# A change to a kernel

A Trainium2 kernel in Tile. Each change is traced through the code before it is run; then its result is given, and at the end why.

## The inputs

From the reference program:

~~~python
kernel_name = 'mk_macaron_d2_jaxref_r8_bc55f7'
~~~

The reference program's inputs, by name, type and shape:

~~~text
L0_attn_x: float32 [8, 512, 128]
L0_attn_Wq: float32 [1024, 128]
L0_attn_Wk: float32 [1024, 128]
L0_attn_Wv: float32 [1024, 128]
L0_attn_Wo: float32 [128, 1024]
L0_attn_bo: float32 [128]
L0_ffn_w_gate: float32 [352, 128]
L0_ffn_w_up: float32 [352, 128]
L0_ffn_w_down: float32 [128, 352]
L1_attn_w_qkv: float32 [6, 128, 384]
L1_attn_w_out: float32 [6, 128, 128]
L1_attn_b_out: float32 [6, 128]
L1_attn_gamma: float32 [6, 128]
L1_attn_beta: float32 [6, 128]
L1_ffn_Wg: float32 [8, 128]
L1_ffn_W1: float32 [8, 256, 128]
L1_ffn_W2: float32 [8, 256, 128]
L1_ffn_W3: float32 [8, 128, 256]
~~~

## The kernel

This version passes the check below.

~~~python
from contextlib import ExitStack
import concourse.bass as bass
from concourse import mybir
from concourse._compat import with_exitstack
from concourse.masks import make_identity
F32 = mybir.dt.float32
I32 = mybir.dt.int32
AF = mybir.ActivationFunctionType
ALU = mybir.AluOpType
AX = mybir.AxisListType
PSUM = bass.MemoryType.PSUM
P = 128
D = 128
NB = 8
TT = 512
NC = TT // P
GT = 4
HEADS, DH = 16, 64
NPAIR = HEADS // 2
FI = 352
FK = [(0, 128), (128, 128), (256, 96)]
BLOCK = 16
E = 8
HID = 256
DEPTH = 6
EPS = 1e-5
EXP_BITS = 0x7F800000
MAGIC = 1.5 * 2.0**22
TOWARD_ZERO = 1.0 - 2.0**-23
@with_exitstack
def macaron_kernel(
    ctx: ExitStack,
    tc,
    x_in: bass.AP,
    wqT: bass.AP,
    wkT: bass.AP,
    wvT: bass.AP,
    woT: bass.AP,
    bo: bass.AP,
    w_gate: bass.AP,
    w_up: bass.AP,
    w_down: bass.AP,
    w_qkv: bass.AP,
    w_vT: bass.AP,
    w_out: bass.AP,
    b_out: bass.AP,
    gammaT: bass.AP,
    betaT: bass.AP,
    wgT: bass.AP,
    w1T: bass.AP,
    w2T: bass.AP,
    w3T: bass.AP,
    out: bass.AP,
):
    nc = tc.nc
    const = ctx.enter_context(tc.tile_pool(name="const", bufs=1))
    stat = ctx.enter_context(tc.tile_pool(name="stat", bufs=2))
    norm = ctx.enter_context(tc.tile_pool(name="norm", bufs=3))
    route = ctx.enter_context(tc.tile_pool(name="route", bufs=2))
    misc = ctx.enter_context(tc.tile_pool(name="misc", bufs=1, space=PSUM))
    ident = const.tile([P, P], F32, name="ident")
    make_identity(nc, ident)
    eps = const.tile([P, 1], F32, name="eps")
    nc.vector.memset(eps, EPS)
    idx8 = const.tile([P, E], F32, name="idx8")
    for e in range(E):
        nc.vector.memset(idx8[:, e : e + 1], float(e - E))
    xs = []
    for t in range(NB):
        xt = const.tile([P, NC, D], F32, name=f"x{t}", tag=f"x{t}")
        xs.append(xt)
    def load_x(t):
        nc.sync.dma_start(xs[t], x_in[t].rearrange("(c p) d -> p c d", p=P))
    load_x(0)
    NW = 3 * P + 3 * P + FI
    wraw = const.tile([P, NW], F32, name="wraw")
    nc.vector.memset(wraw[:, 2 * P : 3 * P], 0.0)
    nc.vector.memset(wraw[:, 5 * P : 6 * P], 0.0)
    for i, w in enumerate((w_gate, w_up)):
        for r, (k0, kn) in enumerate(FK):
            col = (3 * i + r) * P
            nc.scalar.dma_start(wraw[:kn, col : col + P], w[k0 : k0 + kn, :])
    nc.scalar.dma_start(wraw[:, 6 * P :], w_down)
    for t in range(1, NB):
        load_x(t)
    def load(name, shape, src, engine):
        w = const.tile(shape, F32, name=name, tag=name)
        engine.dma_start(w, src)
        return w
    wq_sb = load("wq_sb", [P, HEADS * DH], wqT, nc.sync)
    wk_sb = load("wk_sb", [P, HEADS * DH], wkT, nc.sync)
    wv_sb = load("wv_sb", [P, HEADS * DH], wvT, nc.sync)
    wo_sb = load("wo_sb", [P, NPAIR, D], woT.rearrange("(k p) m -> p k m", p=P), nc.sync)
    bo_sb = load("bo_sb", [P, D], bo.partition_broadcast(P), nc.sync)
    wg_sb = load("wg_sb", [P, E], wgT, nc.sync)
    w1_sb = load("w1_sb", [P, E, HID], w1T, nc.sync)
    w2_sb = load("w2_sb", [P, E, HID], w2T, nc.sync)
    w3_sb = load(
        "w3_sb", [P, E, HID // P, D], w3T.rearrange("e (k p) d -> p e k d", p=P), nc.sync
    )
    wqkv_sb = load("wqkv_sb", [P, DEPTH, 2 * D], w_qkv[:, :, : 2 * D].rearrange("l d c -> d l c"), nc.sync)
    wvT_sb = load("wvT_sb", [P, DEPTH, D], w_vT.rearrange("l d c -> d l c"), nc.sync)
    wout_sb = load("wout_sb", [P, DEPTH, D], w_out.rearrange("l d c -> d l c"), nc.sync)
    bout_sb = load("bout_sb", [P, DEPTH, D], b_out.partition_broadcast(P), nc.sync)
    gamma_sb = load("gamma_sb", [P, DEPTH], gammaT, nc.sync)
    beta_sb = load("beta_sb", [P, DEPTH], betaT, nc.sync)
    def ln_stats(tiles):
        n = len(tiles) * NC
        st = stat.tile([P, n, 6], F32, name="st", tag="st")
        mv = stat.tile([P, n, 2], F32, name="mv", tag="mv", bufs=3)
        for i, xt in enumerate(tiles):
            for c in range(NC):
                nc.vector.bn_stats(st[:, i * NC + c, :], xt[:, c, :])
        for i in range(n):
            nc.vector.bn_aggr(mv[:, i, :], st[:, i, :])
        sd = stat.tile([P, n], F32, name="sd", tag="sd")
        nc.scalar.activation(sd, mv[:, :, 1], AF.Sqrt, bias=eps)
        rstd = stat.tile([P, n], F32, name="rstd", tag="rstd", bufs=3)
        nc.vector.reciprocal(rstd, sd)
        return mv, rstd
    def ln_apply(dst, xt, stats, i):
        mv, rstd = stats
        for c in range(NC):
            k = i * NC + c
            nc.vector.tensor_scalar(
                dst[:, c, :], xt[:, c, :], mv[:, k, 0:1], rstd[:, k : k + 1],
                ALU.subtract, ALU.mult,
            )
    def transpose4(src, name):
        ps = misc.tile([P, TT], F32, name=name, tag="misc")
        for c in range(NC):
            nc.tensor.transpose(ps[:, c * P : (c + 1) * P], src[:, c, :], ident)
        return ps
    def ln_transposed(dst, xt, stats, i):
        xh = norm.tile([P, NC, D], F32, name="xh", tag="xh")
        ln_apply(xh, xt, stats, i)
        ps = transpose4(xh, "xhT")
        nc.scalar.copy(dst, ps)
    def quantize(pool, src, tag, n):
        nb = n // BLOCK
        bc = [P, nb, BLOCK]
        def blocks(t):
            return t.rearrange("p (n k) -> p n k", k=BLOCK)
        sc = pool.tile([P, nb], F32, name=f"{tag}_sc", tag=f"{tag}_sc")
        nc.vector.tensor_reduce(sc, blocks(src), AX.X, ALU.max, apply_absolute_value=True)
        nc.vector.tensor_scalar(sc, sc, 1.0 / 6.0, 1e-12, ALU.mult, ALU.max)
        rs = pool.tile([P, nb], F32, name=f"{tag}_rs", tag=f"{tag}_rs")
        nc.vector.reciprocal(rs, sc)
        xn = pool.tile([P, n], F32, name=f"{tag}_xn", tag=f"{tag}_xn")
        nc.vector.tensor_tensor(blocks(xn), blocks(src), rs[:, :, None].to_broadcast(bc), ALU.mult)
        mg = pool.tile([P, n], F32, name=f"{tag}_mg", tag=f"{tag}_mg")
        nc.vector.tensor_scalar(
            mg.bitcast(I32), xn.bitcast(I32), EXP_BITS, None, ALU.bitwise_and
        )
        nc.vector.tensor_scalar(mg, mg, 1.0, MAGIC, ALU.max, ALU.mult)
        nc.vector.scalar_tensor_tensor(xn, xn, TOWARD_ZERO, mg, ALU.mult, ALU.add)
        nc.vector.tensor_tensor(xn, xn, mg, ALU.subtract)
        xq = pool.tile([P, n], F32, name=f"{tag}_xq", tag=f"{tag}_xq")
        nc.gpsimd.tensor_tensor(blocks(xq), blocks(xn), sc[:, :, None].to_broadcast(bc), ALU.mult)
        return xq
    wgu = const.tile([P, 2, FI], F32, name="wgu")
    wdn = const.tile([P, 3, D], F32, name="wdn")
    with tc.tile_pool(name="wq4", bufs=1) as wpool:
        wq4 = quantize(wpool, wraw, "w4", NW)
        for i in range(2):
            ps = misc.tile([P, TT], F32, name="wT", tag="misc")
            for r, (k0, kn) in enumerate(FK):
                col = (3 * i + r) * P
                nc.tensor.transpose(
                    ps[:, k0 : k0 + kn], wq4[:kn, col : col + P], ident[:kn, :kn]
                )
            nc.scalar.copy(wgu[:, i, :], ps[:, :FI])
        ps = misc.tile([P, TT], F32, name="wdT", tag="misc")
        for r, (k0, kn) in enumerate(FK):
            nc.tensor.transpose(
                ps[:kn, r * D : (r + 1) * D], wq4[:, 6 * P + k0 : 6 * P + k0 + kn], ident
            )
        nc.scalar.copy(wdn[:, 0:2, :].rearrange("p r d -> p (r d)"), ps[:, : 2 * D])
        nc.scalar.copy(wdn[:96, 2, :], ps[:96, 2 * D : 3 * D])
    def ffn4(ph):
        with tc.tile_pool(name=f"f{ph}_sb", bufs=2) as sb, tc.tile_pool(
            name=f"f{ph}_gu", bufs=2, space=PSUM
        ) as ps_gu, tc.tile_pool(name=f"f{ph}_t", bufs=3, space=PSUM) as ps_t:
            stats = {}
            def hidden(t):
                if t % GT == 0:
                    stats[t // GT] = ln_stats(xs[t : t + GT])
                xh = norm.tile([P, NC, D], F32, name="xh", tag="xh")
                ln_apply(xh, xs[t], stats[t // GT], t % GT)
                xq = quantize(sb, xh.rearrange("p c d -> p (c d)"), "x4", NC * D)
                pst = ps_t.tile([P, TT], F32, name="xqT_ps", tag="t")
                for c in range(NC):
                    nc.tensor.transpose(
                        pst[:, c * P : (c + 1) * P], xq[:, c * D : (c + 1) * D], ident
                    )
                xqT = sb.tile([P, TT], F32, name="xqT", tag="xqT")
                nc.scalar.copy(xqT, pst)
                h = sb.tile([P, NC, FI], F32, name="h", tag="h")
                for c in range(NC):
                    pg = ps_gu.tile([P, FI], F32, name="pg", tag="pg")
                    pu = ps_gu.tile([P, FI], F32, name="pu", tag="pu")
                    lhsT = xqT[:, c * P : (c + 1) * P]
                    nc.tensor.matmul(pg, lhsT, wgu[:, 0, :], start=True, stop=True)
                    nc.tensor.matmul(pu, lhsT, wgu[:, 1, :], start=True, stop=True)
                    sg = sb.tile([P, FI], F32, name="sg", tag="sg")
                    nc.scalar.activation(sg, pg, AF.Silu)
                    nc.vector.tensor_tensor(h[:, c, :], sg, pu, ALU.mult)
                return h
            def down(t, h):
                hq = quantize(sb, h.rearrange("p c f -> p (c f)"), "h4", NC * FI)
                hqT = sb.tile([P, 3, TT], F32, name="hqT", tag="hqT")
                for r, (k0, kn) in enumerate(FK):
                    pst = ps_t.tile([P, TT], F32, name="hqT_ps", tag="t")
                    for c in range(NC):
                        nc.tensor.transpose(
                            pst[:kn, c * P : (c + 1) * P],
                            hq[:, c * FI + k0 : c * FI + k0 + kn],
                            ident,
                        )
                    nc.scalar.copy(hqT[:kn, r, :], pst[:kn, :])
                py = ps_t.tile([P, NC, D], F32, name="py", tag="t")
                for c in range(NC):
                    for r, (k0, kn) in enumerate(FK):
                        nc.tensor.matmul(
                            py[:, c, :],
                            hqT[:kn, r, c * P : (c + 1) * P],
                            wdn[:kn, r, :],
                            start=(r == 0),
                            stop=(r == 2),
                        )
                nc.vector.scalar_tensor_tensor(xs[t], py, 0.5, xs[t], ALU.mult, ALU.add)
            h = hidden(0)
            for t in range(NB):
                ahead = hidden(t + 1) if t + 1 < NB else None
                down(t, h)
                h = ahead
    def attention():
        scale = DH**-0.5
        with tc.tile_pool(name="a_sb", bufs=2) as sb, tc.tile_pool(
            name="a_sc", bufs=2, space=PSUM
        ) as ps_s, tc.tile_pool(name="a_pt", bufs=2, space=PSUM) as ps_p, tc.tile_pool(
            name="a_o", bufs=1, space=PSUM
        ) as ps_o:
            stats, hTs, oTs = {}, {}, {}
            qTs, kTs, vs, pos, sums, rs = {}, {}, {}, {}, {}, {}
            probs, probsT = {}, {}
            NPT = NB * NPAIR
            def prepare(b):
                if b % GT == 0:
                    stats[b // GT] = ln_stats(xs[b : b + GT])
                hTs[b] = sb.tile([P, TT], F32, name="hT", tag="hT")
                ln_transposed(hTs[b], xs[b], stats[b // GT], b % GT)
                nc.gpsimd.tensor_tensor(
                    xs[b], xs[b], bo_sb[:, None, :].to_broadcast([P, NC, D]), ALU.add
                )
                oTs[b] = sb.tile([P, NPAIR, TT], F32, name="oT", tag="oT")
            def cols(g):
                return slice(g % NPAIR * P, (g % NPAIR + 1) * P)
            def project_q(g):
                ps = misc.tile([P, TT], F32, name="pq", tag="misc")
                nc.tensor.matmul(ps, wq_sb[:, cols(g)], hTs[g // NPAIR], start=True, stop=True)
                qTs[g] = sb.tile([P, TT], F32, name="qT", tag="qT")
                nc.scalar.mul(qTs[g], ps, scale)
            def project_k(g):
                ps = misc.tile([P, TT], F32, name="pk", tag="misc")
                nc.tensor.matmul(ps, wk_sb[:, cols(g)], hTs[g // NPAIR], start=True, stop=True)
                kTs[g] = sb.tile([P, TT], F32, name="kT", tag="kT")
                nc.scalar.copy(kTs[g], ps)
            def project_v(g):
                ps = misc.tile([P, NC, P], F32, name="pv", tag="misc")
                hT = hTs[g // NPAIR]
                for c in range(NC):
                    nc.tensor.matmul(
                        ps[:, c, :], hT[:, c * P : (c + 1) * P], wv_sb[:, cols(g)],
                        start=True, stop=True,
                    )
                vs[g] = sb.tile([P, NC, P], F32, name="v", tag="v", bufs=3)
                nc.scalar.copy(vs[g], ps)
            def scores(g, c):
                if c == 0:
                    sums[g] = sb.tile([P, NC * 2], F32, name="sums", tag="sums")
                ps = ps_s.tile([P, 2, TT], F32, name="pS", tag="pS")
                for j in range(2):
                    rows = slice(j * DH, (j + 1) * DH)
                    nc.tensor.matmul(
                        ps[:, j, :], qTs[g][rows, c * P : (c + 1) * P], kTs[g][rows, :],
                        start=True, stop=True,
                    )
                probs[g, c] = ps
            def softmax(g, c):
                ps = probs[g, c]
                nmax = sb.tile([P, 2], F32, name="nmax", tag="nmax", bufs=4)
                nc.vector.tensor_reduce(nmax, ps, AX.X, ALU.max, negate=True)
                pe = sb.tile([P, 2, TT], F32, name="pe", tag="pe", bufs=3)
                for j in range(2):
                    nc.scalar.activation(
                        pe[:, j, :], ps[:, j, :], AF.Exp, bias=nmax[:, j : j + 1],
                        accum_out=sums[g][:, 2 * c + j : 2 * c + j + 1],
                    )
                probs[g, c] = pe
            def transposes(g, c):
                half = c // 2
                if c % 2 == 0:
                    probsT[g, half] = sb.tile([P, 2, NC, 2 * P], F32, name="aT", tag="aT", bufs=4)
                pe = probs.pop((g, c))
                for j in range(2):
                    ps = ps_p.tile([P, NC, P], F32, name="pT", tag="pT")
                    for k in range(NC):
                        nc.tensor.transpose(ps[:, k, :], pe[:, j, k * P : (k + 1) * P], ident)
                    dst = probsT[g, half][:, j, :, c % 2 * P : (c % 2 + 1) * P]
                    if j == 1 and c == 3:
                        nc.scalar.copy(dst, ps)
                    else:
                        nc.vector.tensor_copy(dst, ps)
            def times_v(g, half):
                if half == 0:
                    pos[g] = ps_o.tile([P, TT], F32, name="po", tag="po")
                aT = probsT.pop((g, half))
                for k in range(NC):
                    for j in range(2):
                        rows = slice(j * DH, (j + 1) * DH)
                        nc.tensor.matmul(
                            pos[g][rows, half * 2 * P : (half + 1) * 2 * P],
                            vs[g][:, k, rows], aT[:, j, k, :],
                            start=(k == 0), stop=(k == NC - 1),
                        )
            def spread(g):
                rsum = sb.tile([P, NC * 2], F32, name="rsum", tag="rsum")
                nc.vector.tensor_scalar(rsum, sums.pop(g), 1e-10, None, ALU.add)
                nc.vector.reciprocal(rsum, rsum)
                wide = sb.tile([P, NC, P], F32, name="wide", tag="wide", bufs=1)
                nc.gpsimd.tensor_copy(
                    wide.rearrange("p c (j d) -> p (c j) d", d=DH),
                    rsum[:, :, None].to_broadcast([P, NC * 2, DH]),
                )
                ps = transpose4(wide, "pr")
                rs[g] = sb.tile([P, TT], F32, name="r", tag="r", bufs=1)
                nc.scalar.copy(rs[g], ps)
            def finish(g):
                b, pr = divmod(g, NPAIR)
                nc.vector.tensor_tensor(oTs[b][:, pr, :], pos.pop(g), rs.pop(g), ALU.mult)
            def project_out(b):
                py = misc.tile([P, NC, D], F32, name="py", tag="misc")
                for c in range(NC):
                    for k in range(NPAIR):
                        nc.tensor.matmul(
                            py[:, c, :], oTs[b][:, k, c * P : (c + 1) * P], wo_sb[:, k, :],
                            start=(k == 0), stop=(k == NPAIR - 1),
                        )
                nc.vector.tensor_tensor(xs[b], py, xs[b], ALU.add)
            prepare(0)
            project_q(0)
            project_k(0)
            project_v(0)
            pe_order = ExitStack()
            pe_order.enter_context(tc.manual_schedule(engines={mybir.EngineType.PE}))
            for g in range(NPT + 1):
                new, old, nxt = g < NPT, g > 0, g + 1 < NPT
                if new:
                    scores(g, 0)
                    scores(g, 1)
                    softmax(g, 0)
                    softmax(g, 1)
                if nxt:
                    project_q(g + 1)
                if old:
                    transposes(g - 1, 2)
                    times_v(g - 1, 0)
                    transposes(g - 1, 3)
                if nxt:
                    project_k(g + 1)
                if new:
                    scores(g, 2)
                    scores(g, 3)
                    softmax(g, 2)
                    softmax(g, 3)
                if old:
                    spread(g - 1)
                if new:
                    transposes(g, 0)
                if old:
                    times_v(g - 1, 1)
                    finish(g - 1)
                if new:
                    transposes(g, 1)
                if nxt:
                    project_v(g + 1)
                if old and g % NPAIR == 0:
                    project_out(g // NPAIR - 1)
                if g % NPAIR == NPAIR - 3 and g // NPAIR + 1 < NB:
                    prepare(g // NPAIR + 1)
            pe_order.close()
    def first_max(G, n, m, oh):
        bc = [P, n, E]
        idx = idx8[:, None, :].to_broadcast(bc)
        nc.vector.tensor_reduce(m, G, AX.X, ALU.max)
        nc.vector.tensor_tensor(oh, G, m[:, :, None].to_broadcast(bc), ALU.is_equal)
        nc.vector.tensor_tensor(oh, oh, idx, ALU.mult)
        first = route.tile([P, n], F32, name="first", tag="first")
        nc.vector.tensor_reduce(first, oh, AX.X, ALU.min)
        nc.vector.tensor_tensor(oh, idx, first[:, :, None].to_broadcast(bc), ALU.is_equal)
    def moe_route(tiles):
        n = len(tiles) * NC
        bc = [P, n, E]
        stats = ln_stats(tiles)
        hT = route.tile([P, len(tiles), TT], F32, name="mhT", tag="mhT")
        for i, xt in enumerate(tiles):
            ln_transposed(hT[:, i, :], xt, stats, i)
        pg = misc.tile([P, n, E], F32, name="pgate", tag="misc")
        for k in range(n):
            i, c = divmod(k, NC)
            nc.tensor.matmul(
                pg[:, k, :], hT[:, i, c * P : (c + 1) * P], wg_sb, start=True, stop=True
            )
        G = route.tile(bc, F32, name="G", tag="G")
        nc.vector.tensor_copy(G, pg)
        m1 = route.tile([P, n], F32, name="m1", tag="m1")
        m2 = route.tile([P, n], F32, name="m2", tag="m2")
        oh1 = route.tile(bc, F32, name="oh1", tag="oh1")
        oh2 = route.tile(bc, F32, name="oh2", tag="oh2")
        first_max(G, n, m1, oh1)
        nc.vector.scalar_tensor_tensor(G, oh1, -3.0e38, G, ALU.mult, ALU.add)
        first_max(G, n, m2, oh2)
        nc.vector.tensor_tensor(m2, m2, m1, ALU.subtract)
        nc.scalar.activation(m2, m2, AF.Exp)
        nc.vector.tensor_scalar(m1, m2, 1.0, None, ALU.add)
        nc.vector.reciprocal(m1, m1)
        nc.vector.tensor_scalar(m1, m1, 0.5, None, ALU.mult)
        nc.vector.tensor_tensor(m2, m2, m1, ALU.mult)
        w = route.tile(bc, F32, name="wexp", tag="wexp")
        nc.vector.tensor_tensor(w, oh1, m1[:, :, None].to_broadcast(bc), ALU.mult)
        nc.vector.tensor_tensor(oh2, oh2, m2[:, :, None].to_broadcast(bc), ALU.mult)
        nc.vector.tensor_tensor(w, w, oh2, ALU.add)
        return hT, w
    def moe(ph, last):
        NH = HID // P
        with tc.tile_pool(name=f"m{ph}_sb", bufs=3) as sb, tc.tile_pool(
            name=f"m{ph}_h", bufs=2, space=PSUM
        ) as ps_h, tc.tile_pool(name=f"m{ph}_y", bufs=2, space=PSUM) as ps_y:
            def hidden(rhs, e):
                gT = sb.tile([P, NH, TT], F32, name="gT", tag="gT")
                for k in range(NH):
                    cols = slice(k * P, (k + 1) * P)
                    p1 = ps_h.tile([P, TT], F32, name="p1", tag="p1")
                    nc.tensor.matmul(p1, w1_sb[:, e, cols], rhs, start=True, stop=True)
                    p2 = ps_h.tile([P, TT], F32, name="p2", tag="p2")
                    nc.tensor.matmul(p2, w2_sb[:, e, cols], rhs, start=True, stop=True)
                    s = sb.tile([P, TT], F32, name="s", tag="s")
                    nc.scalar.activation(s, p1, AF.Silu)
                    nc.vector.tensor_tensor(gT[:, k, :], s, p2, ALU.mult)
                return gT
            def combine(t, e, gT, w):
                xt = xs[t]
                py = ps_y.tile([P, NC, D], F32, name="pym", tag="pym")
                for c in range(NC):
                    for k in range(NH):
                        nc.tensor.matmul(
                            py[:, c, :], gT[:, k, c * P : (c + 1) * P], w3_sb[:, e, k, :],
                            start=(k == 0), stop=(k == NH - 1),
                        )
                for c in range(NC):
                    kc = (t % GT) * NC + c
                    nc.vector.scalar_tensor_tensor(
                        xt[:, c, :], py[:, c, :], w[:, kc, e : e + 1], xt[:, c, :],
                        ALU.mult, ALU.add,
                    )
                if last and e == E - 1:
                    nc.sync.dma_start(out[t].rearrange("(c p) d -> p c d", p=P), xt)
            behind = None
            for t in range(NB):
                if t % GT == 0:
                    hT, w = moe_route(xs[t : t + GT])
                for e in range(E):
                    hidden_done = hidden(hT[:, t % GT, :], e)
                    if behind is not None:
                        combine(*behind)
                    behind = (t, e, hidden_done, w)
            combine(*behind)
    def linear_attention():
        with tc.tile_pool(name="l_y", bufs=1) as ypool, tc.tile_pool(
            name="l_sb", bufs=6
        ) as sb, tc.tile_pool(name="l_big", bufs=5, space=PSUM) as ps_b, tc.tile_pool(
            name="l_small", bufs=2, space=PSUM
        ) as ps_m:
            def layer(l, batches, ys):
                wq_l = wqkv_sb[:, l, 0:D]
                wk_l = wqkv_sb[:, l, D : 2 * D]
                stats = ln_stats([ys[b] for b in batches])
                hTs, eqs, rqs, eks, rks, ms = [], [], [], [], [], []
                for i, b in enumerate(batches):
                    y = ys[b]
                    xh = norm.tile([P, NC, D], F32, name="xh", tag="xh")
                    ln_apply(xh, y, stats, i)
                    ph = ps_b.tile([P, TT], F32, name="ph", tag="big")
                    for c in range(NC):
                        nc.tensor.transpose(ph[:, c * P : (c + 1) * P], xh[:, c, :], ident)
                    hT = sb.tile([P, TT], F32, name="lhT", tag="hT")
                    nc.scalar.activation(
                        hT, ph, AF.Identity,
                        scale=gamma_sb[:, l : l + 1], bias=beta_sb[:, l : l + 1],
                    )
                    hTs.append(hT)
                    nc.gpsimd.tensor_tensor(
                        y, y, bout_sb[:, l, None, :].to_broadcast([P, NC, D]), ALU.add
                    )
                for hT in hTs:
                    pq = ps_b.tile([P, TT], F32, name="lpq", tag="big")
                    nc.tensor.matmul(pq, wq_l, hT, start=True, stop=True)
                    nmq = sb.tile([P, 1], F32, name="nmq", tag="nmq")
                    nc.vector.tensor_reduce(nmq, pq, AX.X, ALU.max, negate=True)
                    eq = sb.tile([P, TT], F32, name="eq", tag="eq")
                    sq = sb.tile([P, 1], F32, name="sq", tag="sq")
                    nc.scalar.activation(eq, pq, AF.Exp, bias=nmq, accum_out=sq)
                    rq = sb.tile([P, 1], F32, name="rq", tag="rq")
                    nc.vector.reciprocal(rq, sq)
                    eqs.append(eq)
                    rqs.append(rq)
                    pk = ps_b.tile([P, NC, D], F32, name="lpk", tag="big")
                    for c in range(NC):
                        nc.tensor.matmul(
                            pk[:, c, :], hT[:, c * P : (c + 1) * P], wk_l, start=True, stop=True
                        )
                    nmk = sb.tile([P, NC], F32, name="nmk", tag="nmk")
                    nc.vector.tensor_reduce(nmk, pk, AX.X, ALU.max, negate=True)
                    ek = sb.tile([P, NC, D], F32, name="ek", tag="ek")
                    sk = sb.tile([P, NC], F32, name="sk", tag="sk")
                    for c in range(NC):
                        nc.scalar.activation(
                            ek[:, c, :], pk[:, c, :], AF.Exp, bias=nmk[:, c : c + 1],
                            accum_out=sk[:, c : c + 1],
                        )
                    rk = sb.tile([P, NC], F32, name="rk", tag="rk")
                    nc.vector.reciprocal(rk, sk)
                    eks.append(ek)
                    rks.append(rk)
                for i in range(len(batches)):
                    pqt = ps_b.tile([P, NC, D], F32, name="pqt", tag="big")
                    for c in range(NC):
                        nc.tensor.transpose(pqt[:, c, :], eqs[i][:, c * P : (c + 1) * P], ident)
                    eqt = sb.tile([P, NC, D], F32, name="eqt", tag="eqt")
                    nc.vector.tensor_tensor(
                        eqt, pqt, rks[i][:, :, None].to_broadcast([P, NC, D]), ALU.mult
                    )
                    eqs[i] = eqt
                for i in range(len(batches)):
                    pm = ps_m.tile([P, D], F32, name="pm", tag="small")
                    for c in range(NC):
                        nc.tensor.matmul(
                            pm, eqs[i][:, c, :], eks[i][:, c, :], start=(c == 0), stop=(c == NC - 1)
                        )
                    mT = sb.tile([P, D], F32, name="mT", tag="mT")
                    nc.vector.tensor_scalar(mT, pm, rqs[i], None, ALU.mult)
                    ms.append(mT)
                for i in range(len(batches)):
                    pm = ps_m.tile([P, D], F32, name="pm2", tag="small")
                    nc.tensor.matmul(pm, ms[i], wout_sb[:, l, :], start=True, stop=True)
                    ms[i] = sb.tile([P, D], F32, name="lm2", tag="m2")
                    nc.scalar.copy(ms[i], pm)
                for i in range(len(batches)):
                    pm = ps_m.tile([P, D], F32, name="pm3", tag="small")
                    nc.tensor.matmul(pm, wvT_sb[:, l, :], ms[i], start=True, stop=True)
                    ms[i] = sb.tile([P, D], F32, name="lm3", tag="m3")
                    nc.scalar.copy(ms[i], pm)
                for i, b in enumerate(batches):
                    po = ps_b.tile([P, NC, D], F32, name="lpo", tag="big")
                    for c in range(NC):
                        nc.tensor.matmul(
                            po[:, c, :], hTs[i][:, c * P : (c + 1) * P], ms[i], start=True, stop=True
                        )
                    nc.vector.tensor_tensor(ys[b], po, ys[b], ALU.add)
                    if l == DEPTH - 1:
                        nc.gpsimd.tensor_tensor(xs[b], xs[b], ys[b], ALU.add)
            ys = []
            for b in range(NB):
                if b % GT == 0:
                    stats = ln_stats(xs[b : b + GT])
                y = ypool.tile([P, NC, D], F32, name=f"y{b}", tag=f"y{b}")
                ln_apply(y, xs[b], stats, b % GT)
                ys.append(y)
            for l in range(DEPTH):
                for g in range(NB // GT):
                    layer(l, list(range(g * GT, (g + 1) * GT)), ys)
    ffn4(0)
    attention()
    ffn4(1)
    moe(0, last=False)
    linear_attention()
    moe(1, last=True)
def _layouts(inputs):
    import numpy as np
    a = {k: np.asarray(v) for k, v in inputs.items()}
    return {
        "x": a["L0_attn_x"],
        "wqT": a["L0_attn_Wq"].T,
        "wkT": a["L0_attn_Wk"].T,
        "wvT": a["L0_attn_Wv"].T,
        "woT": a["L0_attn_Wo"].T,
        "bo": a["L0_attn_bo"],
        "w_gate": a["L0_ffn_w_gate"],
        "w_up": a["L0_ffn_w_up"],
        "w_down": a["L0_ffn_w_down"],
        "w_qkv": a["L1_attn_w_qkv"],
        "w_vT": a["L1_attn_w_qkv"][:, :, 2 * D :].transpose(0, 2, 1),
        "w_out": a["L1_attn_w_out"],
        "b_out": a["L1_attn_b_out"],
        "gammaT": a["L1_attn_gamma"].T,
        "betaT": a["L1_attn_beta"].T,
        "wgT": a["L1_ffn_Wg"].T,
        "w1T": a["L1_ffn_W1"].transpose(2, 0, 1),
        "w2T": a["L1_ffn_W2"].transpose(2, 0, 1),
        "w3T": a["L1_ffn_W3"].transpose(0, 2, 1),
    }
def kernel(**inputs):
    import numpy as np
    import concourse.bacc as bacc
    import concourse.tile as tile
    from concourse.bass_utils import run_bass_kernel_spmd
    nc = bacc.Bacc("TRN2", target_bir_lowering=False, num_devices=1)
    arrays, args = {}, []
    for name, v in _layouts(inputs).items():
        v = np.ascontiguousarray(v)
        arrays[f"in_{name}"] = v
        args.append(
            nc.dram_tensor(f"in_{name}", v.shape, mybir.dt.from_np(v.dtype), kind="ExternalInput").ap()
        )
    args.append(nc.dram_tensor("out_0", (NB, TT, D), F32, kind="ExternalOutput").ap())
    with tile.TileContext(nc) as tc:
        macaron_kernel(tc, *args)
    r = run_bass_kernel_spmd(nc, [arrays], core_ids=[0])
    return r.results[0]["out_0"]
~~~

## The check

Each version is built for the chip and then run in the instruction-level simulator with its race detector on. The run must end, and the outputs must be finite and agree with the reference within bounds. A version can fail by a data race, a semaphore race, a deadlock, NaN or inf, wrong values, a read of memory that it has not written, or a refusal by the build. The simulator fills memory that was never written with NaN and refuses most reads of bytes that still belong to an earlier tile. Tile gives a tile its slot at its first write; tiles of one tag take their slots in the order in which the code first writes them, while other ready work may be reordered; a deadlock over slots is found when the kernel is built.

## Change 1, to the kernel above

~~~diff
--- before.py
+++ after.py
@@ -56,7 +56,6 @@
     const = ctx.enter_context(tc.tile_pool(name="const", bufs=1))
     stat = ctx.enter_context(tc.tile_pool(name="stat", bufs=2))
     norm = ctx.enter_context(tc.tile_pool(name="norm", bufs=3))
-    route = ctx.enter_context(tc.tile_pool(name="route", bufs=2))
     misc = ctx.enter_context(tc.tile_pool(name="misc", bufs=1, space=PSUM))
     ident = const.tile([P, P], F32, name="ident")
     make_identity(nc, ident)
@@ -65,6 +64,16 @@
     idx8 = const.tile([P, E], F32, name="idx8")
     for e in range(E):
         nc.vector.memset(idx8[:, e : e + 1], float(e - E))
+    ones = const.tile([P, P], F32, name="ones")
+    nc.vector.memset(ones, 1.0)
+    before = const.tile([P, P], F32, name="before")
+    nc.gpsimd.affine_select(
+        before, ones, pattern=[[1, P]], compare_op=ALU.is_gt, fill=0.0, base=0,
+        channel_multiplier=-1,
+    )
+    slot_no = const.tile([1, 40], F32, name="slot_no")
+    for s in range(40):
+        nc.vector.memset(slot_no[:, s : s + 1], float(s))
     xs = []
     for t in range(NB):
         xt = const.tile([P, NC, D], F32, name=f"x{t}", tag=f"x{t}")
@@ -93,11 +102,15 @@
     wo_sb = load("wo_sb", [P, NPAIR, D], woT.rearrange("(k p) m -> p k m", p=P), nc.sync)
     bo_sb = load("bo_sb", [P, D], bo.partition_broadcast(P), nc.sync)
     wg_sb = load("wg_sb", [P, E], wgT, nc.sync)
-    w1_sb = load("w1_sb", [P, E, HID], w1T, nc.sync)
-    w2_sb = load("w2_sb", [P, E, HID], w2T, nc.sync)
-    w3_sb = load(
-        "w3_sb", [P, E, HID // P, D], w3T.rearrange("e (k p) d -> p e k d", p=P), nc.sync
-    )
+    wall = const.tile([P, E * 3 * HID], F32, name="wall")
+    wall_e = wall.rearrange("p (e h) -> p e h", h=3 * HID)
+    nc.sync.dma_start(wall_e[:, :, :HID], w1T)
+    nc.sync.dma_start(wall_e[:, :, HID : 2 * HID], w2T)
+    for k in range(HID // P):
+        nc.sync.dma_start(
+            wall_e[:, :, 2 * HID + k * D : 2 * HID + (k + 1) * D],
+            w3T.rearrange("e (k p) d -> p k e d", p=P)[:, k],
+        )
     wqkv_sb = load("wqkv_sb", [P, DEPTH, 2 * D], w_qkv[:, :, : 2 * D].rearrange("l d c -> d l c"), nc.sync)
     wvT_sb = load("wvT_sb", [P, DEPTH, D], w_vT.rearrange("l d c -> d l c"), nc.sync)
     wout_sb = load("wout_sb", [P, DEPTH, D], w_out.rearrange("l d c -> d l c"), nc.sync)
@@ -390,7 +403,13 @@
                 if g % NPAIR == NPAIR - 3 and g // NPAIR + 1 < NB:
                     prepare(g // NPAIR + 1)
             pe_order.close()
-    def first_max(G, n, m, oh):
+    MG = 4
+    NN = MG * NC
+    NS = 2 * NN + E - 1
+    QS = 4
+    NQ = (NS + QS - 1) // QS
+    EW = 3 * HID
+    def first_max(route, G, n, m, oh):
         bc = [P, n, E]
         idx = idx8[:, None, :].to_broadcast(bc)
         nc.vector.tensor_reduce(m, G, AX.X, ALU.max)
@@ -399,13 +418,16 @@
         first = route.tile([P, n], F32, name="first", tag="first")
         nc.vector.tensor_reduce(first, oh, AX.X, ALU.min)
         nc.vector.tensor_tensor(oh, idx, first[:, :, None].to_broadcast(bc), ALU.is_equal)
-    def moe_route(tiles):
-        n = len(tiles) * NC
+    def moe_route(route, tiles, xg):
+        n = NN
         bc = [P, n, E]
         stats = ln_stats(tiles)
-        hT = route.tile([P, len(tiles), TT], F32, name="mhT", tag="mhT")
+        xh = route.tile([P, n, D], F32, name="mxh", tag="mxh")
+        hT = route.tile([P, len(tiles), TT], F32, name="mhT", tag="mhT", bufs=1)
         for i, xt in enumerate(tiles):
-            ln_transposed(hT[:, i, :], xt, stats, i)
+            xhi = xh[:, i * NC : (i + 1) * NC, :]
+            ln_apply(xhi, xt, stats, i)
+            nc.scalar.copy(hT[:, i, :], transpose4(xhi, "xhT"))
         pg = misc.tile([P, n, E], F32, name="pgate", tag="misc")
         for k in range(n):
             i, c = divmod(k, NC)
@@ -418,64 +440,164 @@
         m2 = route.tile([P, n], F32, name="m2", tag="m2")
         oh1 = route.tile(bc, F32, name="oh1", tag="oh1")
         oh2 = route.tile(bc, F32, name="oh2", tag="oh2")
-        first_max(G, n, m1, oh1)
+        first_max(route, G, n, m1, oh1)
         nc.vector.scalar_tensor_tensor(G, oh1, -3.0e38, G, ALU.mult, ALU.add)
-        first_max(G, n, m2, oh2)
+        first_max(route, G, n, m2, oh2)
+        both = route.tile(bc, F32, name="both", tag="both")
+        nc.vector.tensor_tensor(both, oh1, oh2, ALU.add)
+        both_f = both.rearrange("p n e -> p (n e)")
+        pk = misc.tile([P, 2, n, E], F32, name="prank", tag="misc")
+        nc.tensor.matmul(
+            pk[:, 0].rearrange("p n e -> p (n e)"), before, both_f, start=True, stop=True
+        )
+        nc.tensor.matmul(
+            pk[:, 1].rearrange("p n e -> p (n e)"), ones, both_f, start=True, stop=True
+        )
+        base = [route.tile([P, n + 1, E], F32, name=f"base{i}", tag=f"base{i}") for i in range(2)]
+        nc.vector.memset(base[0][:, 0, :], 0.0)
+        nc.vector.memset(base[1][:, 0, :], 0.0)
+        nc.vector.tensor_copy(base[0][:, 1:, :], pk[:, 1])
+        step = 1
+        while step < n:
+            src, dst = base
+            nc.vector.tensor_tensor(
+                dst[:, 1 + step :, :], src[:, 1 + step :, :], src[:, 1 : n + 1 - step, :], ALU.add
+            )
+            nc.vector.tensor_copy(dst[:, 1 : 1 + step, :], src[:, 1 : 1 + step, :])
+            base = base[::-1]
+            step *= 2
+        base = base[0]
+        slots = route.tile([P, E], F32, name="slots", tag="slots")
+        nc.vector.tensor_scalar(slots, base[:, n, :], 1.0 / P, 0.5 - 0.5 / P, ALU.mult, ALU.add)
+        nc.vector.tensor_scalar(slots, slots, 2.0**23, None, ALU.add)
+        nc.vector.tensor_scalar(slots, slots, -(2.0**23), None, ALU.add)
+        ends = [route.tile([P, E], F32, name=f"end{i}", tag=f"end{i}") for i in range(2)]
+        nc.vector.tensor_copy(ends[0], slots)
+        for step in (1, 2, 4):
+            src, dst = ends
+            nc.vector.tensor_tensor(dst[:, step:], src[:, step:], src[:, : E - step], ALU.add)
+            nc.vector.tensor_copy(dst[:, :step], src[:, :step])
+            ends = ends[::-1]
+        end = ends[0]
+        le = route.tile([1, NQ * QS, E - 1], F32, name="le", tag="le")
+        nc.vector.tensor_tensor(
+            le, end[0:1, None, : E - 1].to_broadcast([1, NQ * QS, E - 1]),
+            slot_no[:, :, None].to_broadcast([1, NQ * QS, E - 1]), ALU.is_le,
+        )
+        of = route.tile([1, NQ * QS], F32, name="of", tag="of")
+        nc.vector.tensor_reduce(of, le, AX.X, ALU.add)
+        nc.vector.tensor_scalar(of, of, float(EW), None, ALU.mult)
+        table = route.tile([1, NQ * QS], I32, name="table", tag="table")
+        nc.vector.tensor_copy(table, of)
+        nc.vector.tensor_tensor(slots, end, slots, ALU.subtract)
+        nc.vector.tensor_scalar(slots, slots, float(P), None, ALU.mult)
+        row = route.tile(bc, F32, name="row", tag="row")
+        nc.vector.tensor_tensor(row, pk[:, 0], base[:, :n, :], ALU.add)
+        nc.vector.tensor_tensor(row, row, slots[:, None, :].to_broadcast(bc), ALU.add)
+        rows = []
+        for j, oh in enumerate((oh1, oh2)):
+            nc.vector.tensor_tensor(oh, oh, row, ALU.mult)
+            rf = route.tile([P, n], F32, name="rf", tag=f"rf{j}")
+            nc.vector.tensor_reduce(rf, oh, AX.X, ALU.add)
+            ri = route.tile([P, n], I32, name="ri", tag=f"ri{j}")
+            nc.vector.tensor_copy(ri, rf)
+            rows.append(ri)
+        for k in range(n):
+            for ri in rows:
+                nc.gpsimd.indirect_dma_start(
+                    xg[:, :], bass.IndirectOffsetOnAxis(ap=ri[:, k : k + 1], axis=0),
+                    xh[:, k, :], None,
+                )
         nc.vector.tensor_tensor(m2, m2, m1, ALU.subtract)
         nc.scalar.activation(m2, m2, AF.Exp)
         nc.vector.tensor_scalar(m1, m2, 1.0, None, ALU.add)
         nc.vector.reciprocal(m1, m1)
         nc.vector.tensor_scalar(m1, m1, 0.5, None, ALU.mult)
         nc.vector.tensor_tensor(m2, m2, m1, ALU.mult)
-        w = route.tile(bc, F32, name="wexp", tag="wexp")
-        nc.vector.tensor_tensor(w, oh1, m1[:, :, None].to_broadcast(bc), ALU.mult)
-        nc.vector.tensor_tensor(oh2, oh2, m2[:, :, None].to_broadcast(bc), ALU.mult)
-        nc.vector.tensor_tensor(w, w, oh2, ALU.add)
-        return hT, w
+        return rows, (m1, m2), table
     def moe(ph, last):
         NH = HID // P
-        with tc.tile_pool(name=f"m{ph}_sb", bufs=3) as sb, tc.tile_pool(
-            name=f"m{ph}_h", bufs=2, space=PSUM
-        ) as ps_h, tc.tile_pool(name=f"m{ph}_y", bufs=2, space=PSUM) as ps_y:
-            def hidden(rhs, e):
-                gT = sb.tile([P, NH, TT], F32, name="gT", tag="gT")
-                for k in range(NH):
-                    cols = slice(k * P, (k + 1) * P)
-                    p1 = ps_h.tile([P, TT], F32, name="p1", tag="p1")
-                    nc.tensor.matmul(p1, w1_sb[:, e, cols], rhs, start=True, stop=True)
-                    p2 = ps_h.tile([P, TT], F32, name="p2", tag="p2")
-                    nc.tensor.matmul(p2, w2_sb[:, e, cols], rhs, start=True, stop=True)
-                    s = sb.tile([P, TT], F32, name="s", tag="s")
-                    nc.scalar.activation(s, p1, AF.Silu)
-                    nc.vector.tensor_tensor(gT[:, k, :], s, p2, ALU.mult)
-                return gT
-            def combine(t, e, gT, w):
-                xt = xs[t]
-                py = ps_y.tile([P, NC, D], F32, name="pym", tag="pym")
-                for c in range(NC):
-                    for k in range(NH):
+        with tc.tile_pool(name=f"m{ph}_r", bufs=2) as route, tc.tile_pool(
+            name=f"m{ph}_sb", bufs=3
+        ) as sb, tc.tile_pool(
+            name=f"m{ph}_h", bufs=3, space=PSUM
+        ) as ps_h, tc.tile_pool(name=f"m{ph}_t", bufs=2, space=PSUM) as ps_t, tc.tile_pool(
+            name=f"m{ph}_y", bufs=2, space=PSUM
+        ) as ps_y, tc.tile_pool(name=f"m{ph}_d", bufs=2, space=bass.MemoryType.DRAM) as dram:
+            def experts(xg, yg, table):
+                for q in range(NQ):
+                    x = sb.tile([P, QS, D], F32, name="xgs", tag="xgs")
+                    nc.sync.dma_start(
+                        x, xg[q * QS * P : (q + 1) * QS * P, :].rearrange("(s p) d -> p s d", p=P)
+                    )
+                    pt = ps_t.tile([P, QS, P], F32, name="xgT_ps", tag="t")
+                    for s in range(QS):
+                        nc.tensor.transpose(pt[:, s, :], x[:, s, :], ident)
+                    xT = sb.tile([P, QS, P], F32, name="xgT", tag="xgT")
+                    nc.scalar.copy(xT, pt)
+                    ats = []
+                    g = sb.tile([P, QS, HID], F32, name="g", tag="g")
+                    for s in range(QS):
+                        k = q * QS + s
+                        at = nc.tensor.value_load(
+                            table[0:1, k : k + 1], min_val=0, max_val=(E - 1) * EW
+                        )
+                        ats.append(at)
+                        ph = ps_h.tile([P, 2, HID], F32, name="ph", tag="h")
                         nc.tensor.matmul(
-                            py[:, c, :], gT[:, k, c * P : (c + 1) * P], w3_sb[:, e, k, :],
-                            start=(k == 0), stop=(k == NH - 1),
-                        )
-                for c in range(NC):
-                    kc = (t % GT) * NC + c
-                    nc.vector.scalar_tensor_tensor(
-                        xt[:, c, :], py[:, c, :], w[:, kc, e : e + 1], xt[:, c, :],
-                        ALU.mult, ALU.add,
-                    )
-                if last and e == E - 1:
-                    nc.sync.dma_start(out[t].rearrange("(c p) d -> p c d", p=P), xt)
-            behind = None
-            for t in range(NB):
-                if t % GT == 0:
-                    hT, w = moe_route(xs[t : t + GT])
-                for e in range(E):
-                    hidden_done = hidden(hT[:, t % GT, :], e)
-                    if behind is not None:
-                        combine(*behind)
-                    behind = (t, e, hidden_done, w)
-            combine(*behind)
+                            ph.rearrange("p a h -> p (a h)"), xT[:, s, :],
+                            wall[:, bass.ds(at, 2 * HID)], start=True, stop=True,
+                        )
+                        nc.scalar.activation(g[:, s, :], ph[:, 0, :], AF.Silu)
+                        nc.vector.tensor_tensor(g[:, s, :], g[:, s, :], ph[:, 1, :], ALU.mult)
+                    gT = sb.tile([P, QS, NH, P], F32, name="gT", tag="gT")
+                    for s2 in range(0, QS, 2):
+                        pt = ps_t.tile([P, 2, NH, P], F32, name="gT_ps", tag="t")
+                        for s in range(2):
+                            for k in range(NH):
+                                nc.tensor.transpose(
+                                    pt[:, s, k, :], g[:, s2 + s, k * P : (k + 1) * P], ident
+                                )
+                        nc.vector.tensor_copy(gT[:, s2 : s2 + 2], pt)
+                    py = ps_y.tile([P, QS, D], F32, name="pym", tag="y")
+                    for s in range(QS):
+                        for k in range(NH):
+                            nc.tensor.matmul(
+                                py[:, s, :], gT[:, s, k, :],
+                                wall[:, bass.ds(ats[s] + (2 * HID + k * D), D)],
+                                start=(k == 0), stop=(k == NH - 1),
+                            )
+                    y = sb.tile([P, QS, D], F32, name="ygs", tag="ygs")
+                    nc.scalar.copy(y, py)
+                    nc.sync.dma_start(
+                        yg[q * QS * P : (q + 1) * QS * P, :].rearrange("(s p) d -> p s d", p=P), y
+                    )
+            def combine(tiles, t0, yg, rows, ws):
+                for i, xt in enumerate(tiles):
+                    for c in range(NC):
+                        k = i * NC + c
+                        for ri, w in zip(rows, ws):
+                            yk = sb.tile([P, D], F32, name="yk", tag="yk", bufs=8)
+                            nc.gpsimd.indirect_dma_start(
+                                yk, None, yg[:, :],
+                                bass.IndirectOffsetOnAxis(ap=ri[:, k : k + 1], axis=0),
+                            )
+                            nc.vector.scalar_tensor_tensor(
+                                xt[:, c, :], yk, w[:, k : k + 1], xt[:, c, :], ALU.mult, ALU.add
+                            )
+                    if last:
+                        nc.sync.dma_start(out[t0 + i].rearrange("(c p) d -> p c d", p=P), xt)
+            pe_order = ExitStack()
+            pe_order.enter_context(tc.manual_schedule(engines={mybir.EngineType.PE}))
+            groups = []
+            for t in range(0, NB, MG):
+                xg = dram.tile([NQ * QS * P, D], F32, name="xg", tag="xg")
+                yg = dram.tile([NQ * QS * P, D], F32, name="yg", tag="yg")
+                groups.append((t, xs[t : t + MG], xg, yg, *moe_route(route, xs[t : t + MG], xg)))
+            for t, tiles, xg, yg, rows, ws, table in groups:
+                experts(xg, yg, table)
+                combine(tiles, t, yg, rows, ws)
+            pe_order.close()
     def linear_attention():
         with tc.tile_pool(name="l_y", bufs=1) as ypool, tc.tile_pool(
             name="l_sb", bufs=6
~~~

### Trace

1. Hunks in order.
 - The `route` pool leaves the outer scope.
 - `ones`, `before` and `slot_no` join `const`.
 - `w1_sb`, `w2_sb` and `w3_sb` become one `wall` of [128, 6144].
 - Constants MG=4, NN=16, NS=39, QS=4, NQ=10, EW=768 appear, and `first_max` takes `route`.
 - `moe_route` gains ranks, a slot table, row numbers and scatters into DRAM `xg`.
 - `moe` gets pools h (3 banks), t (2), y (2) and DRAM (2 bufs), `experts` with register-addressed weights, a gathering `combine`, and manual PE order.

2. Constants. `before` keeps `ones` where j - p > 0, since the pattern step is 1 and the channel multiplier -1. So before[p, j] = 1 for p < j. As lhsT it gives each partition the count of lower partitions choosing an expert. `ones` is written by a full memset before the select, and `slot_no` has 40 memsets for 40 columns. All are written before use.

3. `wall`. Expert e starts at 768e: w1 at 0..255, w2 at 256..511, w3 block k at 512+128k. The k loop covers k = 0 and 1, ending at 768. The whole tile is filled, using 24 KiB, the same bytes as the three removed tiles. The largest register value is 7*768 = 5376; 5376 + 512 = 5888 and 5376 + 640 + 128 = 6144 = the width. No access leaves the tile.

4. Space. PSUM: misc 1 + h 3 + t 2 + y 2 = 8 banks. `ph` [P,2,256] is 2 KiB, and `pt` and `py` are 512 fp32 each, so each fits one bank. SBUF: `sb` takes about 14 KiB x 3 plus 4 KiB of `yk`; `route` about 24 KiB plus small tiles; const about 82 KiB. The sum is near 170 KiB against roughly 208, so room remains.

5. Rank matmuls. `prank` [P,2,16,8] is 256 fp32, one bank. Both matmuls have start=True on disjoint columns. Does the second clear harm the first? The Trainium skill's PSUM page says `first_mm` clears bits and not data, and the first group is already a complete single matmul. The data stand.

6. Prefix scan. Steps run 1, 2, 4, 8: b0 to b1, b1 to b0, b0 to b1, b1 to b0. After four reversals `base[0]` is b0. Row 0 of both is memset to 0. At step 1, dst[2:17] = src[2:17] + src[1:16] and dst[1:2] is copied; at step 8, dst[9:17] = src[9:17] + src[1:9] and dst[1:9] is copied. base[:, k] is therefore the total of chunks before k, and base[:, 16] the whole count.

7. Slot counts. c/128 + 0.5 - 1/256, then +2^23: c=0 gives 0.496, rounded to 0; c=1 gives 0.504, rounded to 1; c=128 gives 1.496, rounded to 1; c=129 gives 2. That is the ceiling. The `ends` scan has three steps (1, 2, 4), and `ends[0]` is then the last destination, with columns below `step` copied each time.

8. Table. `le` is end_e <= s for e = 0..6, and its sum is the expert of slot s. Slots past the end give 7, so the index stays in range. EW times it is exact and becomes I32. `value_load` on PE reads it, and Tile supplies the wait on VectorE. Four registers live per q, plus derived sums; register limits are not printed.

9. Row numbers. row = rank within chunk + base + 128*(start slot). `both` is summed before `oh1` and `oh2` are multiplied in place. The two one-hots differ for every token, so the 2*2048 = 4096 row numbers are unique. The largest slot count is 32 + 7 = 39, so rows stay below 4992, inside 5120. The repeated-index hazard of indirect scatters does not arise.

10. Scatter. For k = 0..15 and two `rows`, each `indirect_dma_start(xg[:, :], ...)` writes 128 rows: 32 DMAs, 4096 rows. Ordering with the later loads is Tile's, as `xg` is a tile in a pool. No fault in order.

11. Which rows of `xg` are read? `experts` loads `xg[q * QS * P : (q + 1) * QS * P, :]` for q = 0..9, that is rows 0..511, then 2560..3071 at q=5, then 4608..5119 at q=9: all 5120. Who wrote them all? Only the scatters of step 10 write `xg`; `dram.tile` is followed by no memset or DMA of zeros. So 5120 - 4096 = 1024 rows of each group have no writer. The count does not depend on routing. Slot 39 (rows 4992..5119) is reached by no token ever, and each partly filled expert leaves padding in its last slot. Unless expert 0 has a multiple of 128 tokens or more than 511, even q=0 meets such rows.

12. Is there any line masking those rows afterwards? The path is `x` -> `nc.tensor.transpose(pt[:, s, :], x[:, s, :], ident)` -> `xT` -> matmul -> `g` -> `gT` -> `py` -> `yg`. Nothing masks or clears. If the transpose moves data only, NaN stays in the padded token's column and later row; if computed as a product with `ident`, 0*NaN would spread to real tokens of the same slot. `combine` gathers only real rows, so in the first reading the final output could be finite. Yet the load DMA has read memory the version never wrote, which the check names as a failure, and NaN flows through matmul and Silu on the way. Whether a read of unwritten DRAM is caught at the DMA or first as a NaN depends on the simulator; the read comes earlier.

13. `yg`: all ten q writes cover 5120 rows, so the gathers read written rows. The two gathers' `yk` tiles rotate over 8 slots, each freed by its VectorE op. `xt` accumulates in place on one engine.

14. Slots and deadlock. Both groups route before any experts run. `xg` and `yg` have 2 buffers for 2 groups. `mxh`, `rf`, `ri`, `m1`, `m2` and `table` have 2. `mhT` has 1, freed by the gate matmuls of group 0, which precede group 1 on PE. `misc` has 1: each tile is consumed by ScalarE or VectorE work depending only on earlier PE work. In `experts`, t is taken by `xgT_ps`, then two `gT_ps`, each evacuated by a copy with no later PE need. Three h tiles serve four s values, with evacuation independent of PE. No cycle.

15. Names. The local `ph` in `experts` shadows the argument only inside that function; pool names are formed outside it. The groups tuple has seven items and is unpacked as seven.

16. Weighing. Routing arithmetic, bounds, banks and slots all close. The one fault is certain on every schedule: 1024 padding rows of `xg` per group are read without having been written, first in `moe(0)`. The forecast is a read of never-written memory at the `xgs` loads, with NaN on the way as the close alternative label; a pass remains only if DRAM tiles escape that check and the transpose confines NaN to padding.

Verdict before the run: it reads memory that it has not written, or goes out of bounds (chance of passing: 20 in 100).

### Result

The version produced NaN or inf.

~~~text
NonfiniteError: xg_10717 has 16256 nan elements, 24.8046875%
~~~

## Trying a fix

Step 11 found this. 16256 at 24.8046875% implies 65536 elements, one 512 x 128 load of `xg`; the NaN equal 127 whole rows, padding that no scatter wrote. The repair writes every row of `xg` before its scatters.

~~~diff
--- before.py
+++ after.py
@@ -590,8 +590,14 @@
             pe_order = ExitStack()
             pe_order.enter_context(tc.manual_schedule(engines={mybir.EngineType.PE}))
+            zeros = sb.tile([P, QS, D], F32, name="zeros", tag="zeros", bufs=1)
+            nc.vector.memset(zeros, 0.0)
             groups = []
             for t in range(0, NB, MG):
                 xg = dram.tile([NQ * QS * P, D], F32, name="xg", tag="xg")
                 yg = dram.tile([NQ * QS * P, D], F32, name="yg", tag="yg")
+                for q in range(NQ):
+                    nc.sync.dma_start(
+                        xg[q * QS * P : (q + 1) * QS * P, :].rearrange("(s p) d -> p s d", p=P), zeros
+                    )
                 groups.append((t, xs[t : t + MG], xg, yg, *moe_route(route, xs[t : t + MG], xg)))
             for t, tiles, xg, yg, rows, ws, table in groups:
~~~

Ten fills cover all 5120 rows of each `xg`, and Tile should order them before the scatters that overlap them. Padding then gives zero through Silu and the matmuls. `zeros` adds 2 KiB per partition and never rotates. The remaining risks are the order between fills and indirect writes, and a wrong value or race in the later register-addressed matmuls or gathers, which the NaN stopped the run from reaching. Chance of passing: 79 in 100.

The patched version passed the check.

The run confirms that filling `xg` ends the NaN and that nothing hidden behind it fails the check; the patched version was not run on a chip. This cures the fault, since padding becomes defined zeros. In exchange, each scatter must wait for the fills it overlaps, and the 4096 rows that the scatters write in each group are written twice, first with zeros and then with tokens. Filling the padding alone would need row numbers from the routing, so the code shows no smaller fixed place.

## Why change 1 failed

The rule comes from the check's text: a consumer must not read bytes that nothing has written. Before the change no padding existed: `ln_transposed` wrote each `hT` block whole, and `hidden` took its token data only from there.

On a chip the harm is unclear. Stale HBM bytes could be NaN, yet only padding rows suffer, and their `yg` rows are never gathered, unless the fp32 transpose spreads NaN along a slot. That was not tested.

The trace in hindsight. The forecast of a failure and its cause was right; the label in the verdict, a read of memory not written, was not the one reported. Step 11 decided it, and its counts hold. Step 16 put that label first, while the check reported NaN elements in `xg`, which settles the doubt left in step 12 about how the fault shows. Whether the transpose would spread NaN to real tokens stays open. Step 8 left register limits open; the patched version keeps the same `value_load` code and passed.

To carry over. When a change packs tokens into padded slots through a scatter, count the rows the scatter writes against the rows later loads read, and find who writes the padding.
